# A change to a kernel

A Trainium2 kernel in raw Bass. Each change is traced through the code before it is run; then its result is given, and at the end why.

## The inputs

From the reference program:

~~~python
kernel_name = 'mk_hybrid_d1_jaxref_r4_32e7fc'
~~~

The reference program's inputs, by name, type and shape:

~~~text
L0_attn_a_x: float32 [4, 512, 512]
L0_attn_a_w_in: float32 [6144, 512]
L0_attn_a_w_out: float32 [512, 2048]
L0_attn_b_Wqa: float32 [512, 384]
L0_attn_b_Wqb: float32 [384, 2048]
L0_attn_b_Wkva: float32 [512, 192]
L0_attn_b_Wkvb: float32 [128, 3072]
L0_attn_b_Wo: float32 [2048, 512]
L0_ffn_gate_w: float32 [512, 8]
L0_ffn_w1: float32 [8, 512, 256]
L0_ffn_b1: float32 [8, 256]
L0_ffn_w2: float32 [8, 256, 512]
L0_ffn_b2: float32 [8, 512]
L0_ffn_shared_w1: float32 [512, 512]
L0_ffn_shared_b1: float32 [512]
L0_ffn_shared_w2: float32 [512, 512]
L0_ffn_shared_b2: float32 [512]
~~~

## The kernel

This version passes the check below. Parts that the changes do not touch are left out, as marked.

~~~python
from contextlib import ExitStack
import numpy as np
import concourse.bass as bass
from concourse import mybir
F32 = mybir.dt.float32
F32R = mybir.dt.float32r
BF16 = mybir.dt.bfloat16
I32 = mybir.dt.int32
U32 = mybir.dt.uint32
ALU = mybir.AluOpType
ACT = mybir.ActivationFunctionType
AX = mybir.AxisListType
P = 128
D = 512
KD = D // P
B = 4
S = 512
NT = S // P
H = 16
DH = 128
HALF = 64
QUARTER = 32
KQ = 3
E = 8
SHARED = 2
TOKENS = B * NT
CAP = B * S
TILES = B * S * 2 // P + E - 1
# ... lines 29 to 31 left out
STARTS = [0, 2 * NT, 3 * NT, TOKENS]
GROUPS = len(STARTS) - 1
GT = 2 * NT
WCOLS = 2 * (1024 + 1024)
SLOT = WCOLS + 264
HF = 256
KH = HF // P
# ... lines 39 to 42 left out
HI, LO = 0, 1
# ... lines 44 to 135 left out
def norm_tile_tensor(nc, pe, m, n, r, b, t):
# ... lines 137 to 140 left out
    for k in range(KD):
        last = nc.tensor.transpose(norm_bank(m, r, b, t)[:, k * P:k * P + P],
                                   normal_rows(m, r, b, t)[:, k * P:k * P + P], m.ident[:, :])
    last.then_inc(n.turned, 1)
OPEN = -1
def nothing(*_):
# ... lines 147 to 179 left out
def attend_tensor(nc, pe, m, a, mla, input_ready, first=nothing, after=nothing):
# ... lines 181 to 192 left out
    def turn(u):
        pe.wait_ge(a.probs_ready, NT * (u + 1))
        for group in ((0,), (1,), (3, 2)):
            col = 0
            for j in group:
                for t in range(j, NT):
                    last = nc.tensor.transpose(m.bank[min(j, 2)][:, col:col + P],
# ... lines 200 to 202 left out
    def times_v(u, h, odd, b):
        pe.wait_ge(a.v_lo, u + 1 if mla else pair_values(h, odd, b))
        v_hi, v_lo = values_of(m, odd and not mla, b)
        for j in range(NT):
# ... lines 207 to 210 left out
            last = product(nc, m.bank[5][:, q0:q0 + n], v_hi[:, at], v_lo[:, at],
# ... lines 212 to 221 left out
    def project_q(s, h, odd, b):
# ... lines 223 to 234 left out
        for k in range(kn):
            at = slice(k * DH, k * DH + DH)
            last = product(nc, m.bank[3][:, :], m.w[HI][:, at], m.w[LO][:, at],
                           m.xT[HI][:, b, k, :], m.xT[LO][:, b, k, :], k == 0, k == kn - 1)
        last.then_inc(a.proj_done, 1)
    def project_k(s, h, odd, b):
# ... lines 241 to 248 left out
        if mla:
            last = product(nc, m.bank[4][0:HALF, :], m.w[HI][:, 512:512 + HALF], m.w[LO][:, 512:512 + HALF],
                           m.ckv[HI][:, b, :], m.ckv[LO][:, b, :], True, True)
        else:
            for k in range(KD):
                at = slice(512 + k * DH, 512 + k * DH + DH)
                last = product(nc, m.bank[4][:, :], m.w[HI][:, at], m.w[LO][:, at],
                               m.xT[HI][:, b, k, :], m.xT[LO][:, b, k, :], k == 0, k == KD - 1)
        last.then_inc(a.proj_done, 1)
    def project_v(s, h, b, half):
        pe.wait_ge(a.k_lo if half else a.q_lo, s + 1)
        for i in range(2):
            t = 2 * half + i
            for k in range(KD):
# ... lines 263 to 266 left out
                last = product(nc, m.bank[3 + half][:, i * 2 * DH:(i + 1) * 2 * DH],
# ... lines 268 to 324 left out
def split_weights(nc, act, m, a, mla, h, part, again, free=nothing):
# ... lines 326 to 334 left out
    src, dst = parts[part]
# ... lines 336 to 342 left out
def attend_scalar(nc, act, m, a, mla, free, first=nothing, mid=nothing, after=nothing, prepare=nothing):
# ... lines 344 to 358 left out
        for part in range(2):
# ... lines 360 to 367 left out
        for g, (dst, n, src) in enumerate(((0, 512, 0), (512, 384, 1), (1024, 384, 2))):
            act.wait_ge(a.pt_done, 3 * u + g + 1)
            nc.scalar.activation(m.pt_hi[:, dst:dst + n], m.bank[src][:, 0:n], ACT.Copy).then_inc(a.pt_hi, 1)
    def step(h, odd, b, n1, new=True, mid=None, hook=nothing):
# ... lines 372 to 398 left out
        if new:
            act.wait_ge(a.proj_done, proj * s + 2)
            if mla:
# ... lines 402 to 411 left out
                if b == 0:
                    nc.scalar.activation(m.wo[HI][:, one(h % 2), :], m.bank[3][:, :].rearrange("p (a n) -> p a n", a=1),
                                         ACT.Copy).then_inc(a.wo_hi, 1)
# ... lines 415 to 417 left out
            else:
                nc.scalar.activation(m.k[HI][:, :], m.bank[4][:, :], ACT.Copy).then_inc(a.k_hi, 1)
# ... lines 420 to 423 left out
        if n1:
            act.wait_ge(a.av_done, u + 1)
            ge(act, a.y_done, 4 * u)
            nc.scalar.activation(m.o[HI][:, :], m.bank[5][:, :], ACT.Copy).then_inc(a.o_hi, 1)
        if new and mla:
            nc.scalar.activation(m.v[HI][:, :], m.ctok[:, b, :], ACT.Copy).then_inc(a.v_hi, 1)
        if new and not mla and not odd:
            for half in range(2):
                act.wait_ge(a.v_done, 4 * h + 2 * b + half + 1)
                for other in range(2):
                    nc.scalar.activation(values_part(values_of(m, other, b)[HI], half), values_bank(m, half, other),
                                         ACT.Copy).then_inc(a.v_hi, 1)
# ... lines 436 to 450 left out
def attend_vector(nc, dve, m, a, mla, first=nothing, mid=nothing, after=nothing):
    proj = a.projections
    def mask_and_max(u, b):
        for t in range(NT):
            out, _ = scores_of(m, t)
            n = (t + 1) * P
            nc.vector.tensor_tensor_reduce(
                out=m.s[:, S_AT[t]:S_AT[t] + n], in0=out[:, 0:n], in1=m.mask[:, S - n:S], scale=-SCALE,
                scalar=FLT_MAX, op0=ALU.add, op1=ALU.min, accum_out=m.top[:, b, t:t + 1]).then_inc(a.masked, 1)
    def add_output(v, b, tiles):
        for t in tiles:
            dve.wait_ge(a.y_done, NT * v + t + 1)
            xt = m.x[:, b * NT + t, :]
            nc.vector.scalar_tensor_tensor(out=xt, in0=m.bank[6 + t % 2][:, :], scalar=m.inv[:, b, t:t + 1],
                                           in1=xt, op0=ALU.mult, op1=ALU.add).then_inc(a.y_added, 1)
    def probs_lo(u):
        for g, (dst, n, src) in enumerate(((0, 512, 0), (512, 384, 1), (1024, 384, 2))):
            dve.wait_ge(a.pt_hi, 3 * u + g + 1)
            nc.vector.tensor_tensor(m.pt_lo[:, dst:dst + n], m.bank[src][:, 0:n],
                                    m.pt_hi[:, dst:dst + n].bitcast(F32), ALU.subtract).then_inc(a.pt_lo, 1)
    def rest(out, bank, hi, done):
        return nc.vector.tensor_tensor(out, bank, hi.bitcast(F32), ALU.subtract).then_inc(done, 1)
    def step(h, odd, b, n1, n2, new=True, mid=None, hook=nothing):
        s = 4 * h + b
        u, v, bu, bv = s - 1, s - 2, (b - 1) % B, (b - 2) % B
        if mid:
            dve.wait_ge(a.y_added, NT * (s - 2))
# ... lines 478 to 536 left out
def rest_weights(nc, pool, m, a, mla, h, part):
    pool.wait_ge(a.w_hi, a.parts * h + part + 1)
    src, dst = weight_parts(mla)[part]
    at = slice(dst[0], dst[1])
    raw = m.wo_raw if mla and part == 2 else m.w_raw
    nc.gpsimd.tensor_tensor(m.w[LO][:, at], raw[:, src[0]:src[1]], m.w[HI][:, at].bitcast(F32),
                            ALU.subtract).then_inc(a.w_lo, 1)
def attend_gpsimd(nc, pool, m, a, mla, prepare=nothing):
# ... lines 545 to 547 left out
        for part in range(2):
# ... lines 549 to 556 left out
    def head(h, odd):
# ... lines 558 to 568 left out
        for b in range(B):
# ... lines 570 to 575 left out
            nc.gpsimd.tensor_tensor(m.qf[HALF:P, :], m.ra[HALF:P, :], m.rb[HALF:P, :],
                                    ALU.add).then_inc(a.rope_added, 1)
# ... lines 578 to 596 left out
def attend_sync(nc, sp, m, a, mla, w_dram, wo_dram, wv_dram=None, prepare=nothing, after=nothing):
# ... lines 598 to 628 left out
        for part in blanks:
# ... lines 630 to 637 left out
def prepare_scalar(nc, act, m, small):
    def prepare(h, odd, part):
        act.wait_ge(m.raw_loaded, 8 * twice_piece(h, odd, part) + 16)
        nc.scalar.activation(m.prep_hi_t, m.raw, ACT.Copy).then_inc(m.prep_hi, 2)
        if isinstance(h, int) and h == 0 and part == 1:
            act.wait_ge(small, SMALL)
            nc.scalar.activation(m.gw[:, :, 0:E], m.gw_raw[:, :, :], ACT.Copy).then_inc(m.gw_split, 1)
            nc.scalar.activation(m.b1hi, m.b1raw, ACT.Copy).then_inc(m.b1_split, 1)
    return prepare
def prepare_gpsimd(nc, pool, m, small):
    def prepare(h, odd, part):
        pool.wait_ge(m.prep_hi, twice_piece(h, odd, part) + 2)
        nc.gpsimd.tensor_tensor(m.raw_lo, m.raw, m.prep_hi_t.bitcast(F32), ALU.subtract).then_inc(m.prep_lo, 2)
        if isinstance(h, int) and h == 0 and part == 1:
# ... lines 652 to 656 left out
            nc.gpsimd.tensor_copy(m.meta[:, :, 0], m.table[:, TOKEN]).then_inc(m.gw_split, 1)
            pool.wait_ge(m.b1_split, 1)
            nc.gpsimd.tensor_tensor(m.b1lo, m.b1raw, m.b1hi.bitcast(F32), ALU.subtract).then_inc(m.b1_split, 1)
            nc.gpsimd.tensor_tensor(m.b2raw, m.b2raw, m.b2both, ALU.add).then_inc(m.b1_split, 1)
# ... lines 661 to 675 left out
def latent_tensor(nc, pe, m, l, f, input_ready, first):
    for b in range(B):
        input_ready(b)
        for c in range(KQ + 2):
            if b == 0 and c == 0:
                pe.wait_ge(l.w_in, 32 * 4)
            if b == 0 and c == KQ - 1:
                pe.wait_ge(f.y_added, NT * B * SHARED)
            if b:
                if c <= KQ:
                    pe.wait_ge(l.lo, (KQ + 1) * (b - 1) + c + 1)
                else:
                    pe.wait_ge(l.rope_out, b)
            for k in range(KD):
                at = slice(k * 384 + c * P, k * 384 + c * P + P) if c < KQ else \
                    slice(k * 192 + HALF * (c - KQ), k * 192 + HALF * (c - KQ) + P)
                w = m.w if c < KQ else m.wo1
# ... lines 693 to 712 stand in the diff
        for c in range(KQ + 1):
            out = m.xT[HI][:, b, c, :] if c < KQ else m.ckv[HI][:, b, :]
            nc.scalar.activation(out, m.bank[LATENT_BANK[c]][:, :], ACT.Copy).then_inc(l.hi, 1)
        act.wait_ge(l.tok_done, b + 1)
        if b == 0:
            act.wait_ge(rt.combined, 4 * NT)
# ... lines 719 to 725 stand in the diff
        if b == 0:
            dve.wait_ge(m.rope_loaded, 32)
# ... lines 728 to 734 stand in the diff
        for c in range(KQ + 1):
            dve.wait_ge(l.hi, (KQ + 1) * b + c + 1)
            lo, hi = (m.xT[LO][:, b, c, :], m.xT[HI][:, b, c, :]) if c < KQ else (m.ckv[LO][:, b, :], m.ckv[HI][:, b, :])
# ... lines 738 to 746 stand in the diff
            combined()
        pool.wait_ge(l.rope_out, b + 1)
        if b:
            pool.wait_ge(l.rope_lo, b)
        if b == B - 1:
            pool.wait_ge(a.w_lo, 3)
        nc.gpsimd.tensor_tensor(m.qf[HALF:P, :], m.ra[HALF:P, :], m.rb[HALF:P, :], ALU.add).then_inc(l.rope_added, 1)
        pool.wait_ge(l.rope_hi, b + 1)
        nc.gpsimd.tensor_tensor(m.xT[LO][HALF:P, b, KQ, :], m.qf[HALF:P, :],
                                m.xT[HI][HALF:P, b, KQ, :].bitcast(F32), ALU.subtract).then_inc(l.rope_lo, 1)
    pool.wait_ge(l.rope_lo, B)
READ = 2
# ... lines 759 to 768 left out
def chained(dve, sem, count):
    def then(op):
# ... lines 771 to 778 left out
def pick_vector(nc, dve, m, g, L, q):
    count = [CHAIN * (GROUPS * L + q)]
    then = chained(dve, g.chain, count)
# ... lines 782 to 784 left out
        then(nc.vector.tensor_reduce(top, logits, axis=AX.X, op=ALU.max))
        then(nc.vector.tensor_tensor(pick, logits, wide(top), ALU.is_equal))
        then(nc.vector.tensor_tensor(pick, pick, across(m.table[:, RAMP], n), ALU.mult))
        then(nc.vector.tensor_reduce(rank, pick, axis=AX.X, op=ALU.max))
        then(nc.vector.tensor_tensor(pick, pick, wide(rank), ALU.is_equal))
    dve.wait_ge(g.logits_done, B * L + STARTS[q + 1] // NT)
    bank, first = (7, 256) if q == 0 else (4, (q - 1) * NT * 2 * E)
# ... lines 792 to 797 left out
    then(nc.vector.scalar_tensor_tensor(out=logits, in0=pick1, scalar=-FLT_MAX,
                                        in1=logits, op0=ALU.mult, op1=ALU.add))
# ... lines 800 to 802 left out
def place_vector(nc, dve, m, g, L, q):
    count = [CHAIN * (GROUPS * L + q) + PICKED]
    then = chained(dve, g.chain, count)
# ... lines 806 to 817 left out
def gate_vector(nc, dve, m, g, L):
    count = [4 * L]
    then = chained(dve, g.gated, count)
# ... lines 821 to 828 left out
COUNT = slice(2 * E + 16, 2 * E + 16 + TILES)
# ... lines 830 to 834 left out
def tables_vector(nc, dve, m, rt, L):
    count = [TABLES * L]
    then = chained(dve, rt.tabled, count)
    total, need, incl, mask, over = m.totals[:, :], m.need[:, 4:4 + E], m.need[:, 12:12 + E], m.mask40, m.sorts
    then(nc.vector.tensor_tensor(total, m.base[:, GROUPS - 1, :], m.table[:, REGION], ALU.subtract))
    steps = m.table[:, STEPS16].rearrange("p (a j) -> p a j", a=1).to_broadcast([P, E, 16])
    then(nc.vector.tensor_tensor(m.over16[:, :, :], wide(total, 16), steps, ALU.is_gt))
    then(nc.vector.tensor_reduce(need, m.over16[:, :, :], axis=AX.X, op=ALU.add))
    then(nc.vector.tensor_tensor(m.scan[:, 0, 4:4 + E], need, m.need[:, 3:3 + E], ALU.add))
    then(nc.vector.tensor_tensor(m.scan[:, 1, 4:4 + E], m.scan[:, 0, 4:4 + E], m.scan[:, 0, 2:2 + E], ALU.add))
    then(nc.vector.tensor_tensor(incl, m.scan[:, 1, 4:4 + E], m.scan[:, 1, 0:E], ALU.add))
    tiles = m.table[:, COUNT].rearrange("p (i a) -> p i a", a=1).to_broadcast([P, TILES, E - 1])
    ends = m.need[:, 12:12 + E - 1].rearrange("p (a e) -> p a e", a=1).to_broadcast([P, TILES, E - 1])
    needs = m.need[:, 4:4 + E - 1].rearrange("p (a e) -> p a e", a=1).to_broadcast([P, TILES, E - 1])
    then(nc.vector.tensor_tensor(mask, ends, tiles, ALU.is_le))
    then(nc.vector.tensor_reduce(over[:, 0, :], mask, axis=AX.X, op=ALU.add))
    then(nc.vector.tensor_tensor(mask, mask, needs, ALU.mult))
    then(nc.vector.tensor_reduce(over[:, 1, :], mask, axis=AX.X, op=ALU.add))
    then(nc.vector.tensor_tensor(over[:, 1, :], m.table[:, COUNT], over[:, 1, :], ALU.subtract))
    then(nc.vector.scalar_tensor_tensor(out=over[:, 1, :], in0=over[:, 0, :], scalar=float(CAP // P),
                                        in1=over[:, 1, :], op0=ALU.mult, op1=ALU.add))
    nc.vector.tensor_copy(m.tab[:, E_AT:E_AT + 2 * TILES],
                          over.rearrange("p a n -> p (a n)")).then_inc(rt.tables_out, 1)
    nc.vector.tensor_copy(m.tab[:, END_AT:END_AT + E], incl).then_inc(rt.tables_out, 1)
    nc.vector.tensor_scalar(m.esc[:, :], over[:, 0, :], -1.0, float(E), ALU.mult, ALU.add).then_inc(rt.tables_out, 1)
    assert count[0] == TABLES * (L + 1)
TABLES = 12
TABLES_OUT = 3
Y_BANK = [2, 5, 6, 7]
HQ_SLOT = [0, 1, 0, 1, 0, 0, 1, 0]
HQ_BEFORE = [None, None, 0, 1, 2, 4, 3, 5]
T_BANK = [3, 4]
H_BANK = [2, 7]
OUT_BANK = [5, 6]
RING = 6
# ... lines 870 to 874 left out
def ffn_tensor(nc, pe, m, n, f, g, rt, a, L, tail=nothing):
    r, s0 = 2 * L + 1, 2 * B * L
    i0 = TILES * L
    def up(v, b, j):
# ... lines 879 to 881 left out
        for k in range(KD):
# ... lines 883 to 887 left out
            last = product(nc, m.bank[j][:, :], w[HI][:, at], w[LO][:, at],
                           m.xT[HI][:, b, k, :], m.xT[LO][:, b, k, :], k == 0, k == KD - 1)
        last.then_inc(f.up_done, 1)
    def down(v, tiles, placed=0):
        s = s0 + v
        if tiles[0] == 0:
            pe.wait_ge(f.h_lo, KH * (s + 1))
# ... lines 895 to 899 left out
        for t in tiles:
# ... lines 901 to 903 left out
            for k in range(KH):
                at = slice(t * P, t * P + P)
                last = product(nc, m.bank[Y_BANK[t]][:, :], m.hq[HI][:, HQ_SLOT[v], k, at], m.hq[LO][:, HQ_SLOT[v], k, at],
                               w[HI][:, k, :], w[LO][:, k, :], k == 0, k == KH - 1)
            last.then_inc(f.y_done, 1)
# ... lines 909 to 912 left out
    def logits(b):
        ge(pe, g.lt_out, B * L + b)
        for k in range(KD):
            for part in (HI, LO):
                last = nc.tensor.matmul(m.bank[3][0:2 * E, :], m.gw[:, k, :], m.xT[part][:, b, k, :],
                                        start=k == 0 and part == HI, stop=k == KD - 1 and part == LO)
        last.then_inc(g.lt_done, 1)
    def turn_logits(b):
        pe.wait_ge(g.lt_out, B * L + b + 1)
        for t in range(NT):
            col = t * 2 * E
            last = nc.tensor.transpose(turned_logits(m, b)[:, col:col + 2 * E], m.lt[b % 2][:, t * P:t * P + P],
                                       m.ident[0:2 * E, 0:2 * E])
# ... lines 926 to 931 stand in the diff
        for j in range(1, n + 1):
            last = nc.tensor.matmul(m.bank[7][:, j * E:n * E + E], m.ones16[:, :],
                                    picked[:, 0:n + 1 - j, :].rearrange("p n e -> p (n e)"),
                                    start=False, stop=j == n)
        last.then_inc(g.rank_done, 1)
    def turn(i):
# ... lines 938 to 941 left out
        for k in range(KD):
            last = nc.tensor.transpose(m.bank[T_BANK[i % 2]][:, k * P:k * P + P], m.xs[i % RING][:, k * P:k * P + P],
                                       m.ident[:, :])
        last.then_inc(rt.turned, 1)
    def route_up(i, slot):
        pe.wait_ge(rt.xs_lo, i0 + i + 1)
        ge(pe, rt.gelu_done, i0 + i - 1)
        if i < 2:
            pe.wait_ge(f.gelu_done, KH * (s0 + B + 1))
# ... lines 951 to 955 left out
        nc.tensor.matmul(out, m.ones[0:2, :], slot[0:2, WCOLS:WCOLS + HF], start=False, stop=True).then_inc(rt.up_done, 1)
    def shared_added(bank):
        pe.wait_ge(f.y_added, NT * (s0 + B) + Y_BANK.index(bank) + 1)
    def turn_hidden(i):
# ... lines 960 to 963 left out
        for k in range(KH):
            last = nc.tensor.transpose(m.bank[H_BANK[i % 2]][:, k * P:k * P + P], m.hs[:, i % 2, k * P:k * P + P],
                                       m.ident[:, :])
        last.then_inc(rt.h_turned, 1)
    def route_down(i, slot):
# ... lines 969 to 972 left out
        for k in range(KH):
# ... lines 974 to 976 left out
            last = product(nc, m.bank[OUT_BANK[i % 2]][:, :], m.hT[HI][:, i % 2, at], m.hT[LO][:, i % 2, at],
                           w, wl, k == 0, k == KH - 1)
        last.then_inc(rt.y_done, 1)
# ... lines 980 to 984 left out
    pe.wait_ge(a.y_added, NT * B * H)
# ... lines 986 to 1001 left out
    pe.wait_ge(f.gelu_done, KH * (s0 + 2))
# ... lines 1003 to 1005 left out
    norm_tile(3, 2)
    norm_tile(3, 3)
# ... lines 1008 to 1017 stand in the diff
    rank(2)
    up(3, 3, 1)
# ... lines 1020 to 1027 left out
    before = None
# ... lines 1029 to 1040 left out
        before = slot
# ... lines 1042 to 1045 left out
    up(B + 2, 2, 1)
    pe.wait_ge(rt.y_out, i0 + TILES)
    down(B + 1, (0, 1, 2, 3))
# ... lines 1049 to 1056 stand in the diff
    def hidden(v, j):
        s, slot = s0 + v, HQ_SLOT[v]
        act.wait_ge(f.up_done, KH * s + j + 1)
        ge(act, f.h_lo, KH * s - KH + j + 1)
# ... lines 1061 to 1064 left out
        act.wait_ge(f.gelu_done, KH * s + j + 1)
        if j == 0 and HQ_BEFORE[v] is not None:
            act.wait_ge(f.y_done, NT * (s0 + HQ_BEFORE[v] + 1))
# ... lines 1068 to 1070 left out
        nc.scalar.activation(m.hq[HI][:, slot, j, :], m.hid[:, j, :], ACT.Copy).then_inc(f.h_hi, 1)
    def norm_tile(b, t):
        norm_tile_scalar(nc, act, m, n, r, b, t)
    def logits(b):
        act.wait_ge(g.lt_done, B * L + b + 1)
        ge(act, g.logits_done, B * L + b - 1)
        nc.scalar.activation(m.lt[b % 2], m.bank[3][0:2 * E, :], ACT.Copy).then_inc(g.lt_out, 1)
    def tag(q):
        act.wait_ge(g.chain, CHAIN * (GROUPS * L + q) + RANKED)
        n, at = group(q)
        first = STARTS[q] % GT
        nc.scalar.activation(m.rows[q > 0][:, first:first + n, D:ROW], m.meta[:, at, :], ACT.Copy).then_inc(g.tagged, 1)
    def input_hi(i):
        act.wait_ge(rt.turned, i0 + i + 1)
        ge(act, rt.up_done, i0 + i - 1)
        nc.scalar.activation(m.xsT[HI][i % 2], m.bank[T_BANK[i % 2]][:, :], ACT.Copy).then_inc(rt.xs_hi, 1)
# ... lines 1087 to 1091 left out
    def gelu(i):
        act.wait_ge(rt.up_done, i0 + i + 1)
        ge(act, rt.h_turned, i0 + i - 1)
        nc.scalar.activation(m.hs[:, i % 2, :], m.bank[i % 2][:, 0:HF], ACT.Gelu).then_inc(rt.gelu_done, 1)
    def hidden_hi(i):
        act.wait_ge(rt.h_turned, i0 + i + 1)
        ge(act, rt.y_done, i0 + i - 1)
        nc.scalar.activation(m.hT[HI][:, i % 2, :], m.bank[H_BANK[i % 2]][:, 0:HF], ACT.Copy).then_inc(rt.h_hi, 1)
# ... lines 1100 to 1106 left out
    act.wait_ge(a.y_done, NT * B * H)
# ... lines 1108 to 1127 left out
    act.wait_ge(f.h_lo, KH * (s0 + B + 1))
    act.wait_ge(f.y_done, NT * (s0 + B))
# ... lines 1130 to 1133 left out
    for i in range(TILES):
# ... lines 1135 to 1139 left out
        if i == 3:
            act.wait_ge(g.gated, 4 * L + 1)
            nc.scalar.activation(m.gap_exp[:, :], m.gap[:, :], ACT.Exp).then_inc(g.exp_done, 1)
        hidden_hi(i)
    for v in range(B + 1, 2 * B):
# ... lines 1145 to 1150 stand in the diff
    i0 = TILES * L
    def rest(v, j):
        slot = HQ_SLOT[v]
        dve.wait_ge(f.h_hi, KH * (s0 + v) + j + 1)
        nc.vector.tensor_tensor(m.hq[LO][:, slot, j, :], m.hid[:, j, :], m.hq[HI][:, slot, j, :].bitcast(F32),
                                ALU.subtract).then_inc(f.h_lo, 1)
    def add(v, tiles=range(NT)):
        b = v % B
        if v < B and b < 2:
            dve.wait_ge(rt.restaged, GT * L + NT * (b + 1))
        for t in tiles:
            dve.wait_ge(f.y_done, NT * (s0 + v) + t + 1)
            xt = m.x[:, b * NT + t, :]
            nc.vector.tensor_tensor(xt, m.bank[Y_BANK[t]][:, :], xt, ALU.add).then_inc(f.y_added, 1)
# ... lines 1165 to 1170 left out
    def mark(i):
        rows = m.xs[i % RING]
# ... lines 1173 to 1175 left out
        nc.vector.scalar_tensor_tensor(out=m.ids[:, i % IDS:i % IDS + 1], in0=m.first[:, i % 2:i % 2 + 1],
                                       scalar=rows[:, D:D + 1], in1=m.table[:, PADS.start + i:PADS.start + i + 1],
                                       op0=ALU.add, op1=ALU.min).then_inc(rt.marked, 1)
# ... lines 1179 to 1182 left out
    def output(i):
        expert = dve.value_load(m.tab[0:1, E_AT + i:E_AT + i + 1], min_val=0, max_val=E - 1)
        dve.wait_ge(rt.y_done, i0 + i + 1)
        if i >= Y_RING:
            dve.wait_ge(rt.y_stored[i % Y_RING], ring_count(Y_RING, L, i - Y_RING))
        nc.vector.tensor_tensor(m.yb[i % Y_RING], m.bank[OUT_BANK[i % 2]][:, :],
                                m.b2[:, bass.ds(expert % 2, 1), :].rearrange("p a n -> p (a n)"),
                                ALU.add).then_inc(rt.y_out, 1)
# ... lines 1191 to 1209 left out
    add(0)
    norm_tile(3, 0)
    norm_tile(3, 1)
    add(1, (0, 1))
# ... lines 1214 to 1216 left out
    add(1, (2, 3))
    place_vector(nc, dve, m, g, L, 1)
    rest(2, 0)
# ... lines 1220 to 1231 stand in the diff
    mark(0)
    input_lo(1)
    mark(1)
    add(B, (0, 1))
    for i in range(TILES):
# ... lines 1237 to 1241 left out
        else:
            add(B, (2, 3))
# ... lines 1244 to 1249 left out
    rest(B + 2, 0)
    rest(B + 2, 1)
    add(B + 1)
# ... lines 1253 to 1263 stand in the diff
        i = NT * b + t
        c = TOKENS * L + i
        xt = m.x[:, i, :]
# ... lines 1267 to 1274 stand in the diff
def ffn_gpsimd(nc, pool, m, n, f, g, rt, a, L, xs_d, ys_d):
    r = 2 * L + 1
    i0 = TILES * L
    def restage(i):
# ... lines 1279 to 1281 left out
        nc.gpsimd.tensor_scalar(m.rows[0][:, i, 0:D], m.x[:, i, :], m.moments[:, b, t, 0:1], m.rstd[:, b, t:t + 1],
                                ALU.subtract, ALU.mult).then_inc(rt.restaged, 1)
    def scatter(i):
# ... lines 1285 to 1291 left out
        for k in range(2):
            nc.gpsimd.indirect_dma_start(xs_d, bass.IndirectOffsetOnAxis(ap=m.pos[:, k, i:i + 1], axis=0),
                                         m.rows[half][:, i % GT, :], None).then_inc(rt.scattered[half], 16)
    def scatter_out(i):
        pool.wait_ge(rt.marked, 2 * (i0 + i + 1))
        pool.wait_ge(rt.y_out, i0 + i + 1)
        nc.gpsimd.indirect_dma_start(ys_d, bass.IndirectOffsetOnAxis(ap=m.ids[:, i % IDS:i % IDS + 1], axis=0),
# ... lines 1299 to 1301 left out
        restage(i)
    pool.wait_ge(m.filled, 32 * PIECES)
    for i in range(TOKENS):
# ... lines 1305 to 1310 stand in the diff
def load_split(sp, ws, piece, at, dst, sem):
    for part in (HI, LO):
        src = ws[piece, :, 1024 * part + at.start:1024 * part + at.stop]
        sp.dma_start(dst[part].bitcast(F32), src).then_inc(sem, 16)
def ffn_sync(nc, sp, m, n, f, g, rt, a, L, ws, bi, bs, xs_d, ys_d, between=nothing, after=nothing):
    r, s0, i0 = 2 * L + 1, 2 * B * L, TILES * L
    whole = slice(0, 1024)
    def load_slot(e):
        s = e % 2
        sp.dma_start(m.slots[:, s, 0:WCOLS].bitcast(F32).rearrange("p (a n) -> p a n", a=2),
                     ws[2 * e:2 * e + 2, :, :].rearrange("a p n -> p a n")).then_inc(rt.w_ready, 16)
# ... lines 1322 to 1330 stand in the diff
    sp.wait_ge(a.wo_lo, H)
    load_split(sp, ws, 2 * E + 3, whole, [t[:, :] for t in m.wob_flat], f.w2b_in)
    sp.wait_ge(a.proj_done, a.projections * B * H)
    load_split(sp, ws, 2 * E, whole, [t[:, 0:1024] for t in m.w], f.w1_in)
    sp.wait_ge(a.y_done, NT * B * H)
# ... lines 1336 to 1345 left out
    for i in range(RING):
        if i == 2:
            sp.wait_ge(f.up_done, KH * (s0 + B + 1))
# ... lines 1349 to 1353 left out
    sp.wait_ge(f.y_done, NT * (s0 + B))
    between()
    for e in range(2, E):
        end = sp.value_load(m.tab[0:1, END_AT + e - 2:END_AT + e - 1], min_val=1, max_val=TILES)
        sp.wait_ge(rt.w_ready, 48 * (E * L + e))
        sp.wait_ge(rt.y_out, end + i0)
# ... lines 1360 to 1371 stand in the diff
        self.moments_done = sem("moments_done")
        self.var_done = sem("var_done")
        self.root_done = sem("root_done")
# ... lines 1375 to 1379 left out
class AttendSems:
    def __init__(self, sem, mla):
# ... lines 1382 to 1404 left out
        self.y_done = sem("y_done")
        self.y_added = sem("y_added")
        self.projections = 2
        self.parts = 3 if mla else 2
        if mla:
            self.combined = sem("combined")
# ... lines 1411 to 1418 left out
class LatentSems:
    def __init__(self, sem):
# ... lines 1421 to 1430 left out
        self.rope_lo = sem("rope_lo")
class GateSems:
    def __init__(self, sem):
# ... lines 1434 to 1440 left out
        self.gated = sem("gated")
        self.exp_done = sem("exp_done")
class RouteSems:
    def __init__(self, sem):
# ... lines 1445 to 1454 left out
        self.up_done = sem("up_done")
        self.gelu_done = sem("gelu_done")
        self.h_turned = sem("h_turned")
        self.h_hi = sem("h_hi")
        self.h_lo = sem("h_lo")
# ... lines 1460 to 1465 stand in the diff
    def __init__(self, sem):
        self.w1_in = sem("w1_in")
# ... lines 1468 to 1470 left out
        self.up_done = sem("up_done")
# ... lines 1472 to 1474 left out
        self.y_done = sem("y_done")
        self.y_added = sem("y_added")
class Buffers:
    pass
def program(nc, x_in, wa, wva, woa, wb, wob, rope, gate, b1, wr, b1r, b2r, b2s, table, out):
    with ExitStack() as ctx:
# ... lines 1481 to 1489 left out
        def full(name, of, cols, dt=F32):
            return nc.alloc_sbuf_tensor_at(name, [P, cols.stop - cols.start], dt, offset=places[of] + 4 * cols.start)
# ... lines 1492 to 1520 left out
        m.var, m.root, m.rstd0, m.rstd = (sb(n, [P, B, NT]) for n in ("var", "root", "rstd0", "rstd"))
# ... lines 1522 to 1542 left out
        doubles = [full(f"row_{name}", name, slice(0, 2 * ROW))[:, :] for name in ("pt_hi", "pt_lo")]
        m.rows = [full(f"rows{i}", "arena", slice(i * SLOT, i * SLOT + GT * ROW))[:, :].rearrange("p (t n) -> p t n", t=GT)
                  for i in range(2)]
        m.meta = sb("meta", [P, TOKENS, ROW - D])
        m.xs = singles + [t[:, k * ROW:(k + 1) * ROW] for t in doubles for k in range(2)]
        m.yb = [full("yb0", "hq_hi", slice(1536, 2048))[:, :], full("yb1", "hq_lo", slice(1536, 2048))[:, :], m.w_raw[:, 1024:1536]]
        flat = [t[:, :, :, :].rearrange("p a k n -> p (a k n)") for t in m.hq]
        turned = full("xs_turned", "xn", slice(0, 1024), F32R)
        m.xsT = [[turned[:, 0:512], turned[:, 512:1024]], [t[:, 1024:1536] for t in m.w]]
        m.wob_flat = [full("w2b_hi", "wo_raw", slice(0, 1024), F32R), full("w2b_lo", "w_raw", slice(0, 1024), F32R)]
# ... lines 1553 to 1568 stand in the diff
        m.logits, m.pick1, m.pick2, m.place = (spare[0][:, 64 * i:64 * i + 64].rearrange("p (n e) -> p n e", e=E) for i in range(4))
        m.over16 = sb("over16", [P, E, 16])
        m.mask40 = spare[1][:, 0:TILES * (E - 1)].rearrange("p (i e) -> p i e", e=E - 1)
        m.sorts = spare[1][:, 274:274 + 2 * TILES].rearrange("p (a i) -> p a i", a=2)
        m.table = sb("table", [P, TABLE])
        m.base, m.totals, m.need, m.scan = sb("base", [P, GROUPS, E]), sb("totals", [P, E]), sb("need", [P, 20]), sb("scan", [P, 2, 12])
        m.posf, m.pos, m.g12 = sb("posf", [P, 2, GT]), sb("pos", [P, 2, TOKENS], U32), sb("g12", [P, 2, TOKENS])
        m.tab = sb("tab", [P, 2 * TILES + E], I32)
        m.top1, m.top2, m.gap, m.gap_exp = (sb(n, [P, TOKENS]) for n in ("top1", "top2", "gap", "gap_exp"))
        m.rank = sb("rank", [P, GT])
        m.esc, m.first, m.ids = sb("esc", [P, TILES]), sb("first", [P, 2]), sb("ids", [P, IDS], U32)
# ... lines 1580 to 1593 left out
        ws, bi, bs, ys_d = (nc.dram_tensor(n, shape, F32, kind="Internal").ap() for n, shape in (
# ... lines 1595 to 1597 left out
        a1, a2 = AttendSems(named("attn"), False), AttendSems(named("mla"), True)
        lat = LatentSems(named("latent"))
        g = GateSems(named("gate"))
        f, rt = ExpertSems(named("expert")), RouteSems(named("route"))
        block = ctx.enter_context(nc.Block())
        @block.sync
        def _(sp):
# ... lines 1605 to 1615 left out
            sp.dma_start(m.table[:, :], table).then_inc(small_loaded, 16)
# ... lines 1617 to 1625 left out
            def load_wkva():
                first = slice(512, 1024)
# ... lines 1628 to 1634 left out
            sp.wait_ge(rt.combined, 4 * NT)
# ... lines 1636 to 1640 left out
            for b in range(B - 1):
                sp.wait_ge(rt.combined, 2 * (TOKENS + NT * (b + 1)))
                sp.dma_start(out[b, :, :].rearrange("(t p) d -> p t d", p=P),
                             m.x[:, b * NT:(b + 1) * NT, :]).then_inc(stored, 16)
            for t in range(NT):
                sp.wait_ge(rt.combined, 2 * (TOKENS + NT * (B - 1) + t + 1))
# ... lines 1647 to 1649 left out
        def _(pool):
# ... lines 1651 to 1654 left out
            nc.gpsimd.tensor_copy(m.blank[:, D:D + 2], m.table[:, PAD]).then_inc(m.zeros_set, 2)
            attend_gpsimd(nc, pool, m, a1, False, prepare_gpsimd(nc, pool, m, small_loaded))
            ffn_gpsimd(nc, pool, m, n, f, g, rt, a1, 0, xs_d[0], ys_d)
            def last_combined():
                pool.wait_ge(rt.combined, 2 * TOKENS)
# ... lines 1660 to 1666 stand in the diff
            pool.wait_ge(a2.v_lo, B * H)
            ffn_gpsimd(nc, pool, m, n, f, g, rt, a2, 1, xs_d[1], ys_d)
        places = {(1, i): (0, i) for i in range(NT)}
# ... lines 1670 to 1672 left out
        def woven(r, stats, start, tile):
            def first(b, i):
                if r == 0:
                    if b == 0 and i == OPEN:
                        stats(1)
                        start(1)
                elif i == OPEN and b < B - 1:
                    stats(b + 1)
                    start(b + 1)
                for (batch, t), place in (later if r else places).items():
                    if place == (b, i):
                        tile(batch, t)
                        if t == NT - 1 and r == 0 and batch < B - 1:
                            start(batch + 1)
                if r == 0 and (b, i) in ((0, 2), (1, OPEN)):
                    stats(b + 2)
            return first
        @block.scalar
        def _(act):
            def root(r):
                return lambda b: norm_root_scalar(nc, act, m, n, r, b)
            def tile(r):
                return lambda b, t: norm_tile_scalar(nc, act, m, n, r, b, t)
            def tiles(r):
                return lambda b: [tile(r)(b, t) for t in range(NT)]
            root(0)(0)
            tiles(0)(0)
# ... lines 1700 to 1706 stand in the diff
            ffn_scalar(nc, act, m, n, f, g, rt, a2, 1, xs_d[1])
        @block.vector
        def _(dve):
# ... lines 1710 to 1722 left out
            def tile(r):
                return lambda b, t: norm_tile_vector(nc, dve, m, n, r, b, t)
            def tiles(r):
                def after(b):
                    for t in range(NT):
                        tile(r)(b, t)
                return after
            both(0)(0)
            tiles(0)(0)
            dve.wait_ge(m.const_set, CONSTS)
# ... lines 1733 to 1747 stand in the diff
                return lambda b, t: norm_tile_tensor(nc, pe, m, n, r, b, t)
            def ready(r):
                return lambda b: pe.wait_ge(n.xt_lo, NT * (B * r + b + 1))
            def ready_and_banks(b):
                ready(0)(b if b < 2 else B - 1)
            def behind(r, bank_free):
                def after(i):
                    if i == 0:
                        bank_free()
                    for t in range(NT):
                        tile(r)(i, t)
                return after
            def latents_ready(b):
                last = b if b == 0 else B - 1
                pe.wait_ge(lat.lo, (KQ + 1) * (last + 1))
                pe.wait_ge(lat.rope_lo, last + 1)
# ... lines 1764 to 1766 left out
            def a2_banks():
                pe.wait_ge(a2.nope_out, B * H)
                pe.wait_ge(a2.rope_out, B * H)
                pe.wait_ge(a2.k_lo, B * H)
# ... lines 1771 to 1779 left out
def kernel(**inputs):
# ... lines 1781 to 1784 left out
    def tiles(w, cols):
# ... lines 1786 to 1801 left out
    def down_rows(w):
        return w.reshape(-1, KH, P, D).transpose(0, 2, 1, 3).reshape(-1, P, KH * D)
    b1 = sb1.reshape(SHARED, KH, P).transpose(2, 0, 1)
    shared = np.stack([up_rows(sw1.reshape(D, 2, HF).transpose(1, 0, 2)), down_rows(sw2.reshape(2, HF, D))], axis=1).reshape(2 * SHARED, P, 1024)
    experts = np.stack([up_rows(arr("L0_ffn_w1")), down_rows(arr("L0_ffn_w2"))], axis=1).reshape(2 * E, P, 1024)
    latent = np.concatenate([tiles(arr("L0_attn_b_Wqa"), 384).reshape(P, -1), tiles(wkva, 192).reshape(P, -1),
                             np.zeros((P, 1792), np.float32)], axis=1)
    wr = np.concatenate([experts, shared, latent.reshape(P, 4, 1024).transpose(1, 0, 2)])
# ... lines 1810 to 1816 stand in the diff
    freqs = inv_freq[:, None] * np.arange(S, dtype=np.float32)[None, :]
    rope = np.stack([np.concatenate([np.cos(freqs), np.cos(freqs)]), np.concatenate([np.sin(freqs), -np.sin(freqs)])]).astype(np.float32)
    arrays = {
        "x_in": c(arr("L0_attn_a_x")), "wa": c(wqk), "wva": c(wv), "woa": c(wo_a),
        "wb": c(wb), "wob": c(wob), "rope": c(rope), "gate": c(tiles(arr("L0_ffn_gate_w"), E)),
        "b1": c(b1), "wr": c(wr), "b1r": c(arr("L0_ffn_b1")), "b2r": c(arr("L0_ffn_b2")),
        "b2s": c(b2s), "table": c(table),
# ... lines 1824 to 1830 left out
~~~

## The check

Each version is built for the chip and then run in the instruction-level simulator with its race detector on. The run must end, and the outputs must be finite and agree with the reference within bounds. A version can fail by a data race, a semaphore race, a deadlock, NaN or inf, wrong values, a read of memory that it has not written, or a refusal by the build. The simulator fills memory that was never written with NaN and refuses most reads of bytes that still belong to an earlier tile. The race detector takes semaphore waits and drains, with what follows from them, as order. Queue order serves between TensorE's matmuls and transposes, except in the row-tile case below; on another engine it does not order a compute instruction's write after an earlier compute instruction's read, whatever the distance. It also counts as data races, when nothing orders them, two engines on one PSUM bank and 32-partition quadrant, reads included; two matmuls from different row tiles of one tiling mode into one bank and quadrant; and two Pool instructions in which different Q7 cores both read or both write the same 16 partitions, the cores being counted from each operand's start partition. A wait on an engine's compute instruction covers its earlier compute instructions. Most reads of SBUF or PSUM bytes last written under another tensor's name are refused, padding included.

## Change 1, to the kernel above

~~~diff
--- before.py
+++ after.py
@@ -693,20 +693,20 @@
                 last = product(nc, m.bank[LATENT_BANK[c]][:, :], w[HI][:, at], w[LO][:, at],
                                m.xT[HI][:, b, k, :], m.xT[LO][:, b, k, :], k == 0, k == KD - 1)
             last.then_inc(l.done, 1)
-            if 0 < c <= KQ:
+            if c:
                 first(b, c - 1)
         pe.wait_ge(l.ckv_out, b + 1)
         ge(pe, l.tok_out, b)
         for t in range(NT):
             last = nc.tensor.transpose(m.bank[7][:, t * P:t * P + P], m.ckv32[:, t * P:t * P + P], m.ident[:, :])
         last.then_inc(l.tok_done, 1)
-        first(b, NT - 1)
 def latent_scalar(nc, act, m, l, rt, first, then):
     for b in range(B):
         for i in range(OPEN, NT - 1):
             first(b, i)
         act.wait_ge(l.done, (KQ + 2) * b + KQ + 1)
         nc.scalar.activation(m.ckv32[:, :], m.bank[5][:, :], ACT.Copy).then_inc(l.ckv_out, 1)
+        first(b, NT - 1)
         act.wait_ge(l.done, (KQ + 2) * (b + 1))
         if b == B - 1:
             then()
@@ -719,7 +719,6 @@
         nc.scalar.activation(m.ctok[:, b, :], m.bank[7][:, :], ACT.Copy).then_inc(l.tok_out, 1)
         act.wait_ge(l.rope_added, b + 1)
         nc.scalar.activation(m.xT[HI][HALF:P, b, KQ, :], m.qf[HALF:P, :], ACT.Copy).then_inc(l.rope_hi, 1)
-        first(b, NT - 1)
 def latent_vector(nc, dve, m, l, first):
     def rotary(b):
         dve.wait_ge(l.done, (KQ + 2) * (b + 1))
@@ -728,7 +727,7 @@
         ge(dve, l.rope_added, b)
         rotate(nc, m, m.bank[6]).then_inc(l.rope_out, 1)
     for b in range(B):
-        for i in range(OPEN, NT - 1):
+        for i in range(OPEN, NT):
             first(b, i)
         if b == B - 1:
             rotary(b)
@@ -738,9 +737,12 @@
             nc.vector.tensor_tensor(lo, m.bank[LATENT_BANK[c]][:, :], hi.bitcast(F32), ALU.subtract).then_inc(l.lo, 1)
         if b < B - 1:
             rotary(b)
-        first(b, NT - 1)
-def latent_gpsimd(nc, pool, m, l, a, then, combined):
+def latent_gpsimd(nc, pool, m, l, a, sum_up, then, combined):
     for b in range(B):
+        if b + 2 < B:
+            if b:
+                pool.wait_ge(l.rope_lo, b)
+            sum_up(b + 2)
         if b == B - 1:
             pool.wait_ge(l.rope_lo, b)
             then()
@@ -926,6 +928,8 @@
         last.then_inc(g.logits_done, 1)
     def rank(q):
         pe.wait_ge(g.chain, CHAIN * (GROUPS * L + q) + PICKED)
+        if q == 1:
+            pe.wait_ge(f.y_added, NT * (s0 + 2))
         n, picked = group(q)[0], m.picked[q > 0]
         nc.tensor.matmul(m.bank[7][:, 0:(n + 1) * E], m.tri16[:, :], picked[:, :, :].rearrange("p n e -> p (n e)"),
                          start=True, stop=False)
@@ -1008,10 +1012,9 @@
     down(1, (2, 3))
     ready(3)
     logits(3)
-    pe.wait_ge(f.y_added, NT * (s0 + 2))
-    rank(1)
     up(2, 2, 0)
     turn_logits(3)
+    rank(1)
     up(2, 2, 1)
     up(3, 3, 0)
     pe.wait_ge(g.placed, GROUPS * L + 2)
@@ -1049,8 +1052,8 @@
     up(B + 3, 3, 0)
     up(B + 3, 3, 1)
     down(B + 2, (0, 1, 2, 3))
+    tail(0)
     down(B + 3, (0, 1, 2, 3))
-    tail(0)
 def ffn_scalar(nc, act, m, n, f, g, rt, a, L, xs_d, root=nothing, tail=nothing):
     r, s0 = 2 * L + 1, 2 * B * L
     i0 = TILES * L
@@ -1145,6 +1148,8 @@
         hidden(v, 0)
         hidden(v, 1)
     root(0)
+    for b in range(1, B if L else 2):
+        scale_scalar(nc, act, m, rt, g, L, b)
     tail(0)
 def ffn_vector(nc, dve, m, n, f, g, rt, a, L, stats=nothing, start=nothing, tail=nothing):
     r, s0 = 2 * L + 1, 2 * B * L
@@ -1220,12 +1225,12 @@
     pick_vector(nc, dve, m, g, L, 2)
     rest(2, 1)
     place_vector(nc, dve, m, g, L, 2)
+    tables_vector(nc, dve, m, rt, L)
     rest(3, 0)
     rest(3, 1)
     add(2)
     rest(B, 0)
     rest(B, 1)
-    tables_vector(nc, dve, m, rt, L)
     add(3)
     dve.wait_ge(rt.tables_out, TABLES_OUT * (L + 1))
     input_lo(0)
@@ -1253,11 +1258,16 @@
     combine_vector(nc, dve, m, rt, L, 0)
     rest(B + 3, 0)
     rest(B + 3, 1)
-    add(B + 2)
     stats(0)
     start(0)
+    add(B + 2)
     tail(0)
+    if L:
+        gather_vector(nc, dve, m, rt, L, 1)
+        gather_vector(nc, dve, m, rt, L, 2)
     add(B + 3)
+    if L:
+        gather_vector(nc, dve, m, rt, L, 3)
 def combine_vector(nc, dve, m, rt, L, b):
     dve.wait_ge(rt.ys_in[b], YS_LOADS[b] * (L + 1))
     for t in range(NT):
@@ -1267,8 +1277,29 @@
         for k in range(2):
             if k:
                 dve.wait_ge(rt.combined, 2 * c + 1)
-            nc.vector.scalar_tensor_tensor(out=xt, in0=m.ys[b][k][t], scalar=m.g12[:, k, i:i + 1],
+            nc.vector.scalar_tensor_tensor(out=xt, in0=m.ys[L][b][k][t], scalar=m.g12[:, k, i:i + 1],
                                            in1=xt, op0=ALU.mult, op1=ALU.add).then_inc(rt.combined, 1)
+    dve.wait_ge(rt.combined, 2 * (TOKENS * L + NT * (b + 1)))
+def scale_scalar(nc, act, m, rt, g, L, b):
+    act.wait_ge(g.gated, 4 * (L + 1))
+    act.wait_ge(rt.ys_in[b], YS_LOADS[b] * (L + 1))
+    for t in range(NT):
+        i = NT * b + t
+        for k in range(2):
+            y = m.ys[L][b][k][t]
+            nc.scalar.activation(y, y, ACT.Copy, scale=m.g12[:, k, i:i + 1]).then_inc(rt.scaled, 1)
+def sum_gpsimd(nc, pool, m, rt, L, b):
+    for t in range(NT):
+        c = (TOKENS - NT) * L + NT * (b - 1) + t
+        pool.wait_ge(rt.scaled, 2 * c + 2)
+        first, second = (m.ys[L][b][k][t] for k in range(2))
+        nc.gpsimd.tensor_tensor(first, first, second, ALU.add).then_inc(rt.summed, 1)
+    pool.wait_ge(rt.summed, (TOKENS - NT) * L + NT * b)
+def gather_vector(nc, dve, m, rt, L, b):
+    for t in range(NT):
+        dve.wait_ge(rt.summed, (TOKENS - NT) * L + NT * (b - 1) + t + 1)
+        xt = m.x[:, NT * b + t, :]
+        nc.vector.tensor_tensor(xt, m.ys[L][b][0][t], xt, ALU.add).then_inc(rt.combined, 2)
     dve.wait_ge(rt.combined, 2 * (TOKENS * L + NT * (b + 1)))
 YS_LOADS = [32, 32, 128, 32]
 IDS = 8
@@ -1305,6 +1336,8 @@
         scatter(i)
     for i in range(TILES):
         scatter_out(i)
+    for b in range(1, B if L else 2):
+        sum_gpsimd(nc, pool, m, rt, L, b)
 def load_rows(eng, m, rt, xs_d, i, block):
     rows = xs_d.rearrange("(r p) d -> r p d", p=P)[bass.ds(block, 1), :, :].rearrange("r p d -> p (r d)")
     eng.dma_start(m.xs[i % RING], rows).then_inc(rt.xs_loaded[i % RING], 16)
@@ -1322,9 +1355,9 @@
         sp.dma_start(m.slots[0:2, s, WCOLS:WCOLS + HF].bitcast(F32), bi[e, :, :]).then_inc(rt.w_ready, 16)
         sp.dma_start(m.b2[:, s, :], bs[e:e + 1, :].to_broadcast([P, D])).then_inc(rt.w_ready, 16)
     def load_output(b):
-        rows = ys_d[0:2 * B * S, :].rearrange("(k b t p) d -> k b p t d", k=2, b=B, t=NT)
+        rows = ys_d[0:2 * B * S, :].rearrange("(k b p t) d -> k b p t d", k=2, b=B, t=NT)
         for k in range(2):
-            for dst, tiles in m.ys_parts[b][k]:
+            for dst, tiles in m.ys_parts[L][b][k]:
                 sp.dma_start(dst, rows[k, b, :, tiles, :]).then_inc(rt.ys_in[b], 16)
     sp.wait_ge(m.prep_stored, 32 * PIECES)
     sp.wait_ge(a.w_lo, a.parts * H)
@@ -1360,12 +1393,13 @@
         load_slot(e)
     for i in range(TILES - Y_RING, TILES):
         sp.wait_ge(rt.y_stored[i % Y_RING], ring_count(Y_RING, L, i))
-    for b in range(B - 1):
+    for b in range(B if L else B - 1):
         load_output(b)
-    sp.wait_ge(f.up_done, KH * (s0 + 2 * B))
-    after()
-    sp.wait_ge(f.y_done, NT * (s0 + 2 * B))
-    load_output(B - 1)
+    if L == 0:
+        sp.wait_ge(f.up_done, KH * (s0 + 2 * B))
+        after()
+        sp.wait_ge(f.y_done, NT * (s0 + 2 * B))
+        load_output(B - 1)
 class NormSems:
     def __init__(self, sem):
         self.stats_done = sem("stats_done")
@@ -1460,6 +1494,8 @@
         self.y_done = sem("y_done")
         self.y_out = sem("y_out")
         self.y_stored = [sem(f"y_stored{i}") for i in range(Y_RING)]
+        self.scaled = sem("scaled")
+        self.summed = sem("summed")
         self.ys_in = [sem(f"ys_in{b}") for b in range(B)]
         self.combined = sem("combined")
 class ExpertSems:
@@ -1553,16 +1589,17 @@
         m.wob = [t[:, :].rearrange("p (k n) -> p k n", k=KH) for t in m.wob_flat]
         arrived = [full(f"arrived{i}", "arena", slice(i * SLOT, i * SLOT + 4096))[:, :].rearrange("p (k t n) -> p k t n", k=2, t=NT)
                    for i in range(2)]
-        late = [full(f"arrived_{name}", name, slice(0, 2048))[:, :].rearrange("p (t n) -> p t n", t=NT) for name in ("hq_hi", "hq_lo")]
+        late = [[full(f"arrived_{name}", name, slice(0, 2048))[:, :].rearrange("p (t n) -> p t n", t=NT) for name in names]
+                for names in (("hq_hi", "hq_lo"), ("xT_hi", "xT_lo"))]
         def parts_of(k):
             return [(doubles[k][:, 0:D].rearrange("p (t n) -> p t n", t=1), slice(0, 1)),
                     (doubles[k][:, ROW:ROW + D].rearrange("p (t n) -> p t n", t=1), slice(1, 2)),
                     (singles[k][:, 0:D].rearrange("p (t n) -> p t n", t=1), slice(2, 3)),
                     (m.b2[:, k:k + 1, :], slice(3, 4))]
-        m.ys_parts = [[[(t[:, k, :, :], slice(0, NT))] for k in range(2)] for t in arrived]
-        m.ys_parts += [[parts_of(k) for k in range(2)], [[(late[k], slice(0, NT))] for k in range(2)]]
-        m.ys = [[[dst[:, t, :] for dst, tiles in m.ys_parts[b][k] for t in range(tiles.stop - tiles.start)]
-                 for k in range(2)] for b in range(B)]
+        m.ys_parts = [[[[(t[:, k, :, :], slice(0, NT))] for k in range(2)] for t in arrived]
+                      + [[parts_of(k) for k in range(2)], [[(last[k], slice(0, NT))] for k in range(2)]] for last in late]
+        m.ys = [[[[dst[:, t, :] for dst, tiles in m.ys_parts[L][b][k] for t in range(tiles.stop - tiles.start)]
+                  for k in range(2)] for b in range(B)] for L in range(2)]
         m.hT = [t[:, 1024:1536].rearrange("p (a n) -> p a n", a=2) for t in flat]
         m.hs = m.s[:, 0:512].rearrange("p (a n) -> p a n", a=2)
         spare = [full(f"spare_{n}", n, slice(2 * ROW, PT_COLS))[:, :] for n in ("pt_hi", "pt_lo")]
@@ -1660,7 +1697,7 @@
                 nc.gpsimd.memset(m.pt_hi[:, PT_ZERO:PT_ZERO + P].bitcast(F32), 0.0).then_inc(m.rezeroed, 1)
                 nc.gpsimd.memset(m.pt_lo[:, PT_ZERO:PT_ZERO + P].bitcast(F32), 0.0).then_inc(m.rezeroed, 1)
                 pool.wait_ge(m.rezeroed, 2)
-            latent_gpsimd(nc, pool, m, lat, a2, lambda: [rest_weights(nc, pool, m, a2, True, 0, part) for part in range(3)],
+            latent_gpsimd(nc, pool, m, lat, a2, lambda b: sum_gpsimd(nc, pool, m, rt, 0, b), lambda: [rest_weights(nc, pool, m, a2, True, 0, part) for part in range(3)],
                           last_combined)
             attend_gpsimd(nc, pool, m, a2, True)
             pool.wait_ge(a2.q_lo, B * H)
@@ -1700,7 +1737,11 @@
             attend_scalar(nc, act, m, a1, False, nothing, woven(0, root(0), nothing, tile(0)), root(1), tiles(1),
                           prepare_scalar(nc, act, m, small_loaded))
             ffn_scalar(nc, act, m, n, f, g, rt, a1, 0, xs_d[0], root(2), tiles(2))
-            latent_scalar(nc, act, m, lat, rt, woven(2, root(2), nothing, tile(2)),
+            def root_and_scale(b):
+                root(2)(b)
+                if b + 1 < B:
+                    scale_scalar(nc, act, m, rt, g, 0, b + 1)
+            latent_scalar(nc, act, m, lat, rt, woven(2, root_and_scale, nothing, tile(2)),
                           lambda: [split_weights(nc, act, m, a2, True, 0, part, False) for part in range(3)])
             attend_scalar(nc, act, m, a2, True, lambda i: act.wait_ge(lat.done, (KQ + 2) * B), nothing, root(3),
                           tiles(3))
@@ -1733,15 +1774,13 @@
             attend_vector(nc, dve, m, a1, False, woven(0, stats(0), start(0), tile(0)), both(1), tiles(1))
             dve.wait_ge(small_loaded, SMALL)
             def finished(b):
-                combine_vector(nc, dve, m, rt, 0, b)
+                gather_vector(nc, dve, m, rt, 0, b)
                 stats(2)(b)
             ffn_vector(nc, dve, m, n, f, g, rt, a1, 0, stats(2), start(2), tiles(2))
             latent_vector(nc, dve, m, lat, woven(2, finished, start(2), tile(2)))
             dve.wait_ge(lat.rope_added, B)
             attend_vector(nc, dve, m, a2, True, nothing, both(3), tiles(3))
             ffn_vector(nc, dve, m, n, f, g, rt, a2, 1)
-            for b in range(1, B):
-                combine_vector(nc, dve, m, rt, 1, b)
         @block.tensor
         def _(pe):
             def tile(r):
@@ -1810,7 +1849,7 @@
     b2s = np.broadcast_to(arr("L0_ffn_shared_b2"), (E, D))
     lane = np.arange(P)[:, None]
     table = np.concatenate([E - np.arange(E), CAP * np.arange(E), [-1], P * np.arange(1, 16), np.arange(TILES)])
-    table = np.concatenate([np.broadcast_to(table, (P, table.size)), B * S + P * np.arange(TOKENS)[None] + lane,
+    table = np.concatenate([np.broadcast_to(table, (P, table.size)), B * S + S * (np.arange(TOKENS)[None] // NT) + NT * lane + np.arange(TOKENS)[None] % NT,
                             np.full((P, 1), 1 << 20), np.full((P, 1), -1),
                             2 * B * S + P * np.arange(TILES)[None] + lane], axis=1).astype(np.float32)
     inv_freq = (1.0 / np.float32(10000.0) ** (np.arange(QUARTER, dtype=np.float32) * np.float32(2.0 / HALF))).astype(np.float32)
~~~

### Trace

1. Hunks in order.
- `latent_tensor`: `first(b, c - 1)` now also runs for c = 4, so tile 3 moves ahead of the bank 7 transposes.
- `latent_scalar`, `latent_vector`: `first(b, NT - 1)` moves earlier.
- `latent_gpsimd`: adds `sum_up(b + 2)` for b = 0, 1.
- `rank`: the `f.y_added` wait moves inside, for q = 1; `rank(1)` moves after `turn_logits(3)`.
- `ffn_tensor`: `tail(0)` moves before `down(B + 3)`.
- `ffn_scalar`: adds `scale_scalar`.
- `ffn_vector`: `tables_vector` and `stats(0)`/`start(0)` move earlier; adds `gather_vector` for L = 1.
- New `scale_scalar`, `sum_gpsimd`, `gather_vector`; new semaphores `scaled`, `summed`.
- `load_output`: row order becomes `(k b p t)`; for L = 1 all four loads are issued at once.
- `m.ys` is indexed by L; batch 3 of L = 1 lands in `xT_hi`/`xT_lo`.
- The host table of token ids changes.

2. Counts. `scaled` gains 8 per batch. For L = 0 the order is b = 1 (ffn), then 2 and 3 (`root_and_scale(1)`, `(2)`; `b + 1 < B` stops b = 3), total 24. `sum_gpsimd` waits `2c + 2`: 2 for (L0, b1, t0), 24 for (L0, b3, t3), 26 for (L1, b1, t0), 48 last. `summed` gains 4 per batch, 12 per layer; `gather_vector` waits 1 to 12, then 13 to 24. `combined` gains 2 × 4 = 8 per batch, as `combine_vector` gave. A wait such as `2 * (TOKENS + NT * (B - 1) + t + 1)` is even and falls on one increment. Each semaphore has one in-order producer. The counts agree.

3. Token order. Partition p, token tile i gets id `B * S + S * b + 4p + t`, and `(k b p t)` reads row `k*2048 + b*512 + 4p + t` into partition p, tile t. This is a consistent bijection. How the first choice's id is derived from this column is left out.

4. Deadlock, L = 0. Scalar at OPEN of b = 0 runs `root(2)(1)`, which needs vector `finished(1)`, which needs `summed` 4, which needs `scaled` 8 from `ffn_scalar`, issued earlier. `scale_scalar(2)` needs `ys_in[2]`, loaded without further waits. Pool `sum_up(2)` runs first in b = 0 and needs only that. At b = 1, `scale_scalar(3)` needs `load_output(3)`, behind `f.y_done` of the ffn and `after()`. Pool `sum_up(3)` follows `rope_lo` 1 and precedes `rope_out` 2; scalar's scale at OPEN of b = 1 needs nothing from Pool's b = 1. For tile 3, PE issues `first(b, 2)` after c = 3 and `first(b, 3)` after c = 4. Scalar runs tile 3 after the `ckv32` copy, which needs `l.done` for c = 3 only. Vector runs tile 3 before its `l.hi` waits. PE's c waits `l.lo` and `rope_out` concern batch b − 1, already issued. No cycle shows. The bank waits inside `norm_tile_*` are left out.

5. `tail(0)` before `down(B + 3)`. PE's tail needs vector `stats(0)`, `start(0)` and scalar `root(0)`; scalar's `hidden(B + 3)` precedes `root(0)` and needs only `up(B + 3)`. Scalar's `scale_scalar(1)` sits before its tail and needs `ys_in[1]`, issued before the `up_done` wait. No cycle. Does the tail's bank collide with `add(B + 2)` reading banks 2, 5, 6, 7? `norm_bank` and `behind`'s `bank_free` are left out. Vector runs `add(B + 2)` before its own tail, so the matter is not decided by printed lines.

6. `stats(0)` before `add(B + 2)`. It reads batch 0 of `m.x`, last written by `combine_vector(0)`, which ends on a `combined` wait; `add(B + 2)` touches batch 2. Disjoint.

7. `gather_vector` against `add` on `m.x`, L = 1. `gather(1)` reads and writes tiles written by `add(B + 1)`; `gather(2)` follows `add(B + 2)`, and `gather(3)` follows `add(B + 3)` directly. Is there a wait on `f.y_added`? `gather_vector` has only `summed` waits. The old code had `combine_vector(1, 1..3)` after `add(B + 3)`; each ends with `dve.wait_ge(rt.combined, ...)`, and a wait on an engine's compute instruction covers its earlier compute instructions. So the old `combine(1)` was covered for `add(B + 1)` by the end of `combine(0)`, and its own closing wait covered `add(B + 2)` and `add(B + 3)` for batches 2 and 3.

8. The new sequence. `gather(1)`: `add(B + 1)` precedes `combine_vector(0)`, whose closing wait covers it. `gather(2)`: `gather(1)`'s closing wait at 2 × (16 + 8) = 48 covers `add(B + 2)`. `gather(3)`: `gather(2)`'s closing wait comes before `add(B + 3)` and cannot cover it. The lines are `add(B + 3)`, then `if L: gather_vector(..., 3)`. `add` writes `m.x[:, 12..15, :]` and increments `f.y_added`; its waits are on `f.y_done` only, since `v < B` is false. `gather(3)` then waits `summed` ≥ 21 to 24 and reads and rewrites tiles 12 to 15.

9. Does `summed` carry `add(B + 3)`? Pool waits `scaled`; scalar waited `g.gated`, `ys_in[3]` and its `hidden` waits (`up_done`, `h_lo`, `gelu_done`, `y_done`). With L = 1, `load_output(3)` no longer waits `f.y_done` of the last expert. Everything in that chain from VectorE was issued before `add(B + 3)`. Nothing orders the two. For t = 3 the last add writes tile 15 and three gathers intervene; the Trainium skill, "VectorE: DVE Perf Modes", warns that a same-engine read after write is unsafe without a semaphore, with one intervening op removing the stale read on the chip. The check, however, says queue order on a non-TensorE engine does not order a write after an earlier read at any distance. `add` reads `xt` as `in1` and `gather` writes it, so the pair is a write after a read with no wait, on each of four tiles. For L = 0, `gather(3)` follows the closing waits of `gather(1)` and `(2)`, which come after `add(B + 3)`; closed there.

10. Batch 3 into `xT`, L = 1. The DMA overwrites 2048 columns of `xT_hi`/`xT_lo`, batch 0 if four k-blocks of 512 make a batch. `up(B, 0, ·)` is ordered by `sp.wait_ge(f.up_done, KH * (s0 + B + 1))`, and `up(B+2)`, `up(B+3)` read batches 2 and 3. No later read of batch 0 under `xT` is printed.

11. Remaining places. `rank(1)` keeps its `y_added` wait of 8 + 4·s0 for bank 7. `tables_vector` follows `place_vector(2)` directly and reads `m.base`; the body of `place_vector` is left out, so whether that read is covered cannot be settled. Pool's in-place add has all operands in SBUF from partition 0; `m.b2`, `doubles` and `singles` are read under the names the DMA wrote. A `[P, 1]` scale on a Copy activation is an operand the Trainium skill, "ScalarE: Activation LUTs", describes.

12. Weighing. Counts, ids and waits show no deadlock or wrong values. The fault the printed lines show is `gather(3)` rewriting `m.x` tiles 12 to 15 behind `add(B + 3)` in layer 1 with no covering wait, present on every schedule. The unsettled places of steps 5 and 11 would also be data races. The forecast is a data race.

Verdict before the run: it fails with a data race (chance of passing: 12 in 100).

### Result

The version failed with a data race.

~~~text
RaceCondition: Single-core race (core 0)
READ(x) without proper synchronization with prior op WRITE(x) which is DVE instruction #3767, but this READ is only synchronized with DVE instructions through #3766.
Prior Instruction I-10201 : DVE TensorTensor wait:S[expert_y_done]>=61 out=[dt.float32@x_set+6144:[[8192, 128], [1, 512]]] in=[dt.float32@bank2_set:[[512, 128], [1, 512]], dt.float32@x_set+6144:[[8192, 128], [1, 512]]] op=AluOpType.add  update:S[expert_y_added]++1
Current Instruction I-10209 : DVE TensorTensor out=[dt.float32@x_set+6144:[[8192, 128], [1, 512]]] in=[dt.float32@arrived_xT_hi_70_set:[[2048, 128], [1, 512]], dt.float32@x_set+6144:[[8192, 128], [1, 512]]] op=AluOpType.add  update:S[route_combined]+=2
~~~

## Trying a fix

Step 9 found this: `x_set+6144` is tile 12, `expert_y_done>=61` is the first tile of `add(B + 3)` in layer 1, and the `arrived_xT_hi` read is `gather_vector` for batch 3. The message names the read; a wait on `f.y_added` at 64 is missing.

~~~diff
--- before.py
+++ after.py
@@ -1268,4 +1268,5 @@
     add(B + 3)
     if L:
+        dve.wait_ge(f.y_added, NT * (s0 + 2 * B))
         gather_vector(nc, dve, m, rt, L, 3)
 def combine_vector(nc, dve, m, rt, L, b):
~~~

In layer 1 `s0` is 8, so the wait asks for 4 * 16 = 64, which the last tile of `add(B + 3)` supplies. It covers all four adds, reads and writes, before tiles 12 to 15 are touched. No deadlock follows, since those adds come earlier in the same queue. Batches 1 and 2 already have closing waits. The remaining risk is a later fault, in the last gathers or stores, that this one hid. Chance of passing: 90 in 100.

The patched version passed the check.

The run confirms that the wait for 64 removes the reported race and that no later fault shows in the simulator; the patched version was not run on a chip. It cures the fault and keeps every hunk. The wait is coarser than it need be: the first gather of batch 3 waits for all four adds, where a per-tile count would do.

## Why change 1 failed

The check states the rule that decides the case: on VectorE only waits and drains give order. In the kernel before the change, the closing `rt.combined` wait of `combine_vector` for batch 1 came after `add(B + 3)` and protected batch 3. Harm on a chip is unclear: one intervening DVE op removed the measured stale read, and three adds stand between this pair. The failing version on a chip: not run.

The trace in hindsight. Steps 8 and 9 decided it. Step 9 classed the pair under the check's rule as a write after a read; the message reports the gather's read after the add's write. Both hazards lie on the same tile and one wait closes both. Step 7 is wrong that `gather_vector` has only `summed` waits: it ends on a wait on `rt.combined`, which step 8 uses. Step 5 is wrong that `hidden(B + 3)` needs only `up(B + 3)`: it also waits for `f.h_lo` from `rest(B + 2, ...)` and, through `HQ_BEFORE`, for `f.y_done` of `down(B + 1)`; both are issued earlier, so no cycle follows. Steps 3, 4, 5, 10 and 11 rested partly on left-out lines. The patched version keeps those places unchanged and passes, so in the simulator they raise no fault: bank use by `tail(0)`, `tables_vector` reading `m.base`, and the load into `xT`.

To carry over. When instructions on one engine other than TensorE are reordered or replaced, check for each two that touch the same bytes, at least one of them writing, that a semaphore wait or a drain, or what follows from them, orders the earlier before the later. Of an engine's compute instructions, a closing wait of a neighbouring call covers only the instruction it waits on and those issued before it on the same engine.
